# Two cross-attention layers, one differential, one masked, with mixture-of-experts feed-forward

A Trainium2 kernel in raw Bass, and a series of changes to it. Each change is traced through the code, then its result is given.

Each layer normalises the tokens, runs `attend` over 32 batches, projects the result and applies a mixture of experts. In `attend` the five engines run one program each, and every batch takes 12 steps of 125 keys. Queries, keys, mask and maxima sit in three slots of `qstack` and `kstack`, so batch n is scored while batch n+1 is searched for its row maxima and batch n+2 is prepared. The bank `spare_ps` is shared by the uses listed in `where`, and each use waits for the copy-out of the one before it. Ordering between engines in `attend` comes from counting semaphores, and nearly all awaited values are computed from the batch number.

## The inputs

The reference program's inputs, by name, type and shape:

~~~text
x: float32 [32, 56, 128]
ctx_1024: float32 [32, 1500, 128]
mask_BxSxS2_bk1: bool [32, 56, 1500]
g_xattn: float32 [2]
g_ffn: float32 [2]
L0_xattn_Wq: float32 [128, 128]
L0_xattn_Wk: float32 [128, 128]
L0_xattn_Wv: float32 [128, 128]
L0_xattn_Wp: float32 [128, 128]
L0_xattn_bp: float32 [128]
L0_xattn_lq1: float32 [4]
L0_xattn_lk1: float32 [4]
L0_xattn_lq2: float32 [4]
L0_xattn_lk2: float32 [4]
L0_xattn_subln_w: float32 [8]
L0_ffn_router_w: float32 [8, 128]
L0_ffn_router_b: float32 [8]
L0_ffn_w_up: float32 [8, 256, 128]
L0_ffn_w_down: float32 [8, 128, 256]
L0_ffn_shared_w_up: float32 [1, 256, 128]
L0_ffn_shared_w_down: float32 [1, 128, 256]
L1_xattn_Wq: float32 [128, 128]
L1_xattn_bq: float32 [128]
L1_xattn_Wk: float32 [128, 128]
L1_xattn_bk: float32 [128]
L1_xattn_Wv: float32 [128, 128]
L1_xattn_bv: float32 [128]
L1_xattn_Wo: float32 [128, 128]
L1_xattn_bo: float32 [128]
L1_ffn_w12: float32 [8, 512, 128]
L1_ffn_w3: float32 [8, 128, 256]
L1_ffn_gate_w: float32 [8, 128]
~~~

## The kernel

This version passes the check below. Parts that the changes do not touch are left out, as marked.

~~~python
import math
from contextlib import ExitStack
import numpy as np
import concourse.bass as bass
from concourse import mybir
F32 = mybir.dt.float32
F16 = mybir.dt.float16
U8 = mybir.dt.uint8
ALU = mybir.AluOpType
ACT = mybir.ActivationFunctionType
AX = mybir.AxisListType
B, SQ, D, SK = 32, 56, 128, 1500
TOKENS = B * SQ
TT = 2 * SQ
NTT = TOKENS // TT
CH = 4
NCH = NTT // CH
CW = CH * TT
VH, VD = 16, 8
KT = 125
NKT = SK // KT
THIRD = 4
NTHIRD = NKT // THIRD
TK = THIRD * KT
NE = 8
FF = 256
EPS = 1e-5
LAMBDA_INIT = 0.8 - 0.6 * math.exp(-0.3 * 4)
QK_UP = 64.0
EXP_SCALE = 1.0 / (QK_UP * QK_UP)
BIG = 32768.0
SLOTS = 3
class Layer:
    def __init__(self, name, heads, hd, group_dims, masked):
        self.name = name
        self.heads, self.hd = heads, hd
# ... lines 37 to 52 left out
L1 = Layer("L1", 16, 8, 16, True)
def at_least(eng, sem, value):
    if isinstance(value, int) and value <= 0:
        return
    eng.wait_ge(sem, value)
def build(nc, a, out):
    ctx = ExitStack()
    with ctx:
        def sb(name, shape, dt=F32):
            return ctx.enter_context(nc.sbuf_tensor(name, shape, dt))
        def sem(name):
            return ctx.enter_context(nc.semaphore(name))
        score_ps = [ctx.enter_context(nc.psum_tensor(f"score_ps{i}", [128, 2, 512], F32)) for i in range(2)]
        max_ps = [ctx.enter_context(nc.psum_tensor(f"max_ps{i}", [128, 512], F32)) for i in range(2)]
        acc_ps = ctx.enter_context(nc.psum_tensor("acc_ps", [128, 512], F32))
        spare_ps = ctx.enter_context(nc.psum_tensor("spare_ps", [128, 512], F32))
        bank = [score_ps[0][:, 0, :], score_ps[0][:, 1, :], score_ps[1][:, 0, :], score_ps[1][:, 1, :],
                max_ps[0][:, :], max_ps[1][:, :], acc_ps[:, :], spare_ps[:, :]]
        X = sb("X", [TT, NTT, D])
# ... lines 72 to 128 left out
        with nc.Block() as block:
            @block.sync
            def _(sp):
                for dst, src in loads:
                    sp.dma_start(dst, src).then_inc(s_in, 16)
            @block.gpsimd
            def _(pool):
                for i in range(SLOTS):
                    nc.gpsimd.memset(vext[i][:, :, :, :], 0.0).then_inc(s_set, 1)
                pool.wait_ge(s_set, SLOTS)
                for i in range(SLOTS):
                    for h in range(2):
                        nc.gpsimd.memset(vext[i][:, :, :, 16 * h + VD:16 * h + VD + 1], 1.0)
                nc.gpsimd.memset(neg_half[:, :], -0.5)
# ... lines 143 to 160 left out
            def _(act):
                act.wait_ge(s_tanh, 1)
                nc.scalar.activation(lam_s[:, 2:4], lam_s[:, 0:2], ACT.Exp).then_inc(s_tanh, 1)
                nc.scalar.activation(tg[:, :], tg[:, :], ACT.Tanh).then_inc(s_tanh, 1)
        q_dram = nc.dram_tensor("q_parts", (2, D, TOKENS), F16).ap()
        k_dram = nc.dram_tensor("k_parts", (2, D, SK), F16).ap()
        T = dict(nc=nc, a=a, q_dram=q_dram, k_dram=k_dram, sem=sem, bank=bank, score_ps=score_ps, max_ps=max_ps, acc_ps=acc_ps, spare_ps=spare_ps,
                 X=X, XnT=XnT, attnT=attnT, ident=ident, neg_half=neg_half, tg=tg, small=small, kstack=kstack,
# ... lines 169 to 183 left out
        with nc.Block() as block:
            @block.sync
            def _(sp):
                sp.dma_start(out.rearrange("(t p) d -> p t d", p=TT), X[:, :, :]).then_inc(s_out, 16)
                sp.wait_ge(s_out, 16)
def apart(eng):
    eng.nop(nofuse=True)
def chain(eng, s):
    count = [0]
    def link(instruction):
        count[0] += 1
        instruction.then_inc(s, 1)
        eng.wait_ge(s, count[0])
    return link
def carve(words, start, shape):
    n = int(np.prod(shape))
    flat = words[:, 2 * start:2 * (start + n)].bitcast(F32)
    if len(shape) == 1:
        return flat
    if len(shape) == 2:
        return flat.rearrange("p (a b) -> p a b", a=shape[0])
    return flat.rearrange("p (a b c) -> p a b c", a=shape[0], b=shape[1])
def normalise(T, tag, layer):
# ... lines 207 to 226 left out
    MT = 4
    with nc.Block() as block:
        if layer is not None:
            @block.sync
            def _(sp):
                if layer == 1:
                    src = a["mask"].rearrange("(t p) k -> p t k", p=TT)
                    for c in range(NTT // MT):
                        sp.dma_start(mask_row[:, c * MT * SK:(c + 1) * MT * SK].rearrange("p (t k) -> p t k", t=MT),
                                     src[:, MT * c:MT * c + MT, :]).then_inc(s_mask, 16)
                sp.wait_ge(s_qh, NCH)
                sp.dma_start(T["q_dram"][0, :, :], T["qh"][:, :]).then_inc(s_qd, 16)
                sp.wait_ge(s_ql, NCH)
                sp.dma_start(T["q_dram"][1, :, :], T["ql"][:, :]).then_inc(s_qd, 16)
                sp.wait_ge(s_qd, 32)
        @block.vector
        def _(dve):
            link = chain(dve, sem(tag + "_chain"))
            def wide(v):
                return v.unsqueeze(2).to_broadcast([TT, CH, D])
            def first(c):
                x = X[:, CH * c:CH * c + CH, :]
                s = [st[:, k, CH * c:CH * c + CH] for k in range(6)]
                link(nc.vector.reduce_sum(s[0], x, AX.X))
                link(nc.vector.tensor_scalar(s[1], s[0], 1.0 / D, None, ALU.mult))
                link(nc.vector.tensor_tensor(xn[:, CH * c:CH * c + CH, :], x, wide(s[1]), ALU.subtract))
                xm = xn[:, CH * c:CH * c + CH, :]
                link(nc.vector.tensor_tensor(xsq[:, :, :], xm, xm, ALU.mult))
                link(nc.vector.reduce_sum(s[2], xsq[:, :, :], AX.X))
                nc.vector.tensor_scalar(s[3], s[2], 1.0 / D, EPS, ALU.mult, ALU.add).then_inc(s_var, 1)
            def second(c):
                dve.wait_ge(s_rstd, c + 1)
                xm = xn[:, CH * c:CH * c + CH, :]
                nc.vector.tensor_tensor(xm, xm, wide(st[:, 4, CH * c:CH * c + CH]), ALU.mult).then_inc(s_xn, 1)
            for c in range(NCH):
                first(c)
# ... lines 263 to 267 left out
            if layer == 1:
# ... lines 269 to 272 left out
                for c in range(NCH):
# ... lines 274 to 277 left out
                    link(nc.vector.tensor_tensor(dst, ps, bq, ALU.add))
                    nc.vector.tensor_tensor(dst, dst, wide(keep[:, CH * c:CH * c + CH]), ALU.mult).then_inc(s_qs, 1)
            for c in range(NCH):
                dve.wait_ge(s_qh, c + 1)
                nc.vector.tensor_tensor(T["ql"][:, CW * c:CW * c + CW], bank[c][:, 0:CW],
                                        T["qh"][:, CW * c:CW * c + CW], ALU.subtract).then_inc(s_ql, 1)
        @block.gpsimd
        def _(pool):
            for c in range(NCH):
                pool.wait_ge(s_var, c + 1)
                nc.gpsimd.tensor_tensor(st[:, 4, CH * c:CH * c + CH], st[:, 3, CH * c:CH * c + CH],
                                        T["neg_half"][0:TT, 0:CH], ALU.pow).then_inc(s_rstd, 1)
        @block.tensor
        def _(pe):
# ... lines 292 to 305 left out
            for c in range(NCH):
                pe.wait_ge(s_qs, c + 1)
                for t in range(CH):
                    last = nc.tensor.transpose(bank[c][:, TT * t:TT * t + TT], xn[:, CH * c + t, :], ident[0:TT, 0:TT])
                last.then_inc(s_qt, 1)
        @block.scalar
        def _(act):
            for c in range(NCH):
                act.wait_ge(s_xt, c + 1)
                nc.scalar.activation(XnT[:, CW * c:CW * c + CW], bank[c][:, 0:CW], ACT.Copy).then_inc(s_xnt, 1)
            if layer is None:
                return
            if layer == 0:
                for c in range(NCH):
                    act.wait_ge(s_qn, c + 1)
                    nc.scalar.activation(xn[:, CH * c:CH * c + CH, :].rearrange("p t d -> p (t d)"), bank[4 + c][0:TT, :],
                                         ACT.Copy, scale=head_scale).then_inc(s_qs, 1)
            for c in range(NCH):
                act.wait_ge(s_qt, c + 1)
                nc.scalar.activation(T["qh"][:, CW * c:CW * c + CW], bank[c][:, 0:CW], ACT.Copy).then_inc(s_qh, 1)
def attend(T, L):
    nc, a, sem, ident, small = T["nc"], T["a"], T["sem"], T["ident"], T["small"]
    score_ps, max_ps, acc_ps, spare_ps = T["score_ps"], T["max_ps"], T["acc_ps"], T["spare_ps"]
    probs, ctx_in, ctxT, khl, vext = T["probs"], T["ctx_in"], T["ctxT"], T["khl"], T["vext"]
    qrows, mask_in, mask_big, out_sb = T["qrows"], T["mask_in"], T["mask_big"], T["out_sb"]
    max_part, neg_max, max_rows = T["max_part"], T["neg_max"], T["max_rows"]
    turned, rden, heads_out, attn, attn_sq, rms, attn_n = (T[k] for k in ("turned", "rden", "heads_out", "attn", "attn_sq", "rms", "attn_n"))
    layer = 0 if L is L0 else 1
    GD, NG, GC, H = L.group_dims, L.groups, L.group_cols, L.halves
    kstack = [T["kstack"][i][:, 0:NG * SK].rearrange("p (g k) -> p g k", g=NG) for i in range(SLOTS)]
    qstack = [T["qstack"][i][:, 0:L.cols].rearrange("p (g c) -> p g c", g=NG) for i in range(SLOTS)]
    Wk, Wv = small[f"WkT{layer}"], small[f"WvT{layer}"]
    R = L.rows
    S = L.heads // VH
    s_const = sem(L.name + "_constant_rows")
    s_ctx = sem(L.name + "_context_loaded")
    s_mask = sem(L.name + "_mask_loaded")
    s_big = sem(L.name + "_mask_scaled")
    s_ks = [sem(f"{L.name}_kstack_filled{i}") for i in range(SLOTS)]
    s_qr = sem(L.name + "_query_rows_loaded")
    s_kd = sem(L.name + "_keys_stored")
    s_mrow = [sem(f"{L.name}_maximum_rows_filled{i}") for i in range(SLOTS)]
    s_ctxT = sem(L.name + "_ctxT_ready")
    s_kh = sem(L.name + "_key_high_ready")
    s_kl = sem(L.name + "_key_low_ready")
    s_v = sem(L.name + "_values_ready")
    s_qs = sem(L.name + "_qstack_ready")
    s_ready = sem(L.name + "_spare_filled")
    s_turned = sem(L.name + "_turned_output_ready")
    s_rden = sem(L.name + "_reciprocals_ready")
    s_at = sem(L.name + "_attnT_ready")
    s_scores = sem(L.name + "_scores_ready")
    s_exp = sem(L.name + "_probs_ready")
    s_av = sem(L.name + "_weighted_values_done")
    s_piece = sem(L.name + "_max_scores_ready")
    s_red = sem(L.name + "_max_reduced")
    s_neg = sem(L.name + "_negative_max_ready")
    s_mr = sem(L.name + "_max_split")
    s_os = sem(L.name + "_output_copied")
    s_attn = sem(L.name + "_attention_normalised")
    CONST = 16 * SLOTS * NG * (2 if L.masked else 1)
    K_INC = 16 * (3 * NTHIRD + 1 if L.masked else 3 * NG)
    Q_INC = 16 * 3
    M_INC = 32
    LAST = NKT - 1
    prep = [("T", 0), ("K", 0), ("T", 1), ("K", 1), ("T", 2), ("K", 2), ("V", 0), ("V", 1), ("V", 2)]
    if L is L0:
        where = {("T", 0): (0, 0), ("K", 0): (1, 0), ("F", 0): (1, 1), ("T", 1): (2, 0), ("F", 1): (2, 1), ("K", 1): (3, 0),
                 ("T", 2): (4, 0), ("K", 2): (5, 0), ("V", 0): (6, 0), ("V", 1): (7, 0), ("V", 2): (8, 0), ("A", 0): (9, 0),
                 ("M", 0): (9, 1)}
    else:
        where = {("T", 0): (0, 0), ("K", 0): (0, 1), ("T", 1): (1, 0), ("K", 1): (2, 0), ("T", 2): (2, 1), ("K", 2): (3, 1),
                 ("F", 0): (4, 1), ("F", 1): (5, 1), ("V", 0): (6, 1), ("V", 1): (7, 1), ("A", 0): (8, 1), ("V", 2): (9, 0),
                 ("M", 0): (9, 1)}
    per_step = L.pieces // NKT
    AHEAD = 3
    early = AHEAD * per_step
    turnaround = [("F", i) for i in range(L.uses_f)] + [("A", 0)]
    def spare_uses(has_f, has_m, has_p):
        uses = (prep if has_p else []) + (turnaround if has_f else []) + ([("M", 0)] if has_m else [])
        return sorted(uses, key=lambda u: where[u])
    FULL = len(spare_uses(True, True, True))
    PROLOGUE = 2 * len(prep) + 1
    FIRST = PROLOGUE + len(prep) + 1
    LOOPS = (B - 5) // SLOTS
    class At:
        def __init__(self, j, c):
            self.j, self.c = j, c
            self.n = j * SLOTS + c
            self.slot = c % SLOTS
            self.turn = j + c // SLOTS
        def plus(self, d):
            return At(self.j, self.c + d)
    def iterations(eng, body, prologue=None, epilogue=None):
        if prologue:
            prologue()
        body(At(0, 0), PROLOGUE, spare_uses(False, True, True), False, True, True)
        with eng.Fori(0, LOOPS) as j:
            for c in range(1, 1 + SLOTS):
                at = At(j, c)
                body(at, (at.n - 1) * FULL + FIRST, spare_uses(True, True, True), True, True, True)
        before = FIRST + SLOTS * LOOPS * FULL
        for n in range(SLOTS * LOOPS + 1, B):
            has_m, has_p = n + 1 < B, n + 2 < B
            uses = spare_uses(True, has_m, has_p)
            body(At(0, n), before, uses, True, has_m, has_p)
            before += len(uses)
        if epilogue:
            epilogue(before)
    def copied_out(at, kind, i):
        p = at.plus(2)
        return {"T": (s_ctxT, NTHIRD * p.n + i + 1), "K": (s_kl, NTHIRD * p.n + i + 1),
                "V": (s_v, NTHIRD * p.n + i + 1), "M": (s_mr, at.n + 2),
                "F": (s_turned, (at.n - 1) * L.uses_f + i + 1), "A": (s_at, at.n)}[kind]
    def at_step(uses, base, t, side):
        return [(kind, i, base + k) for k, (kind, i) in enumerate(uses) if where[kind, i] == (t, side)]
    def searched(at, t, k):
        if k >= per_step:
            return []
        d, p = (1, early + t * per_step + k) if t < NKT - AHEAD else (2, (t - NKT + AHEAD) * per_step + k)
        return [] if isinstance(at.n, int) and at.n + d >= B else [(at.plus(d), p)]
    with nc.Block() as block:
        @block.sync
        def _(sp):
            for i in range(SLOTS):
                for g in range(NG):
                    sp.dma_start(kstack[i][R - 2:R, g, :], a["ones_rows"]).then_inc(s_const, 16)
                if L.masked:
                    for g in range(NG):
                        sp.dma_start(qstack[i][3 * GD:3 * GD + SQ, g, :], a["big_ident"]).then_inc(s_const, 16)
            sp.wait_ge(s_const, CONST)
            def load(at):
                sp.dma_start(ctx_in[:, :, :],
                             a["ctx"][bass.ds(at.n, 1), :, :].rearrange("b (p t) d -> (b p) t d", t=NKT)).then_inc(s_ctx, 16)
                if L.masked:
                    at_least(sp, s_big, at.n)
                    sp.dma_start(mask_in[:, :], a["mask"][bass.ds(at.n * SQ, SQ), :]).then_inc(s_mask, 16)
            def load_q(at):
                at_least(sp, s_qs, at.n)
                apart(sp)
                for row, part in ((0, 0), (GD, 1), (2 * GD, 0)):
                    sp.dma_start(qrows[row:row + GD, 0:NG, :],
                                 T["q_dram"][part, :, bass.ds(at.n * SQ, SQ)].rearrange("(g r) q -> r g q", g=NG)).then_inc(s_qr, 16)
            def fill_k(at):
                sp.wait_ge(s_kl, NTHIRD * (at.n + 1))
                for g in range(NG):
                    for row, part in ((0, 0), (GD, 0), (2 * GD, 1)):
                        sp.dma_start(kstack[at.slot][row:row + GD, g, :],
                                     khl[GD * g:GD * g + GD, part, :]).then_inc(s_ks[at.slot], 16)
            def fill_mask(at):
                sp.wait_ge(s_big, at.n + 1)
                sp.dma_start(kstack[at.slot][3 * GD:3 * GD + SQ, :, :],
                             mask_big[:, :].unsqueeze(1).to_broadcast([SQ, NG, SK])).then_inc(s_ks[at.slot], 16)
            def fill_k_third(at, i):
                sp.wait_ge(s_kl, NTHIRD * at.n + i + 1)
                apart(sp)
                k = slice(TK * i, TK * i + TK)
                sp.dma_start(T["k_dram"][:, :, k].rearrange("a p k -> p a k"), khl[:, :, k]).then_inc(s_kd, 16)
                sp.wait_ge(s_kd, 16 * (NTHIRD * at.n + i + 1))
                for row, part in ((0, 0), (GD, 0), (2 * GD, 1)):
                    sp.dma_start(kstack[at.slot][row:row + GD, :, k],
                                 T["k_dram"][part, :, k].rearrange("(g r) k -> r g k", g=NG)).then_inc(s_ks[at.slot], 16)
            def fill_m(at):
                sp.wait_ge(s_mr, at.n + 1)
                for part in range(2):
                    row = L.score_rows + part
                    sp.dma_start(T["qstack"][at.slot][row:row + 1, 0:L.cols],
                                 max_rows[0:L.pair_tiles, part, :]).then_inc(s_mrow[at.slot], 16)
            def fill(at, after):
                if L.masked:
                    fill_mask(at)
                    for i in range(NTHIRD - 1):
                        fill_k_third(at, i)
                sp.wait_ge(s_ctxT, NTHIRD * (at.n + 1))
                if after:
                    load(at.plus(1))
                if L.masked:
                    fill_k_third(at, NTHIRD - 1)
                else:
                    fill_k(at)
                if after:
                    load_q(at.plus(1))
            def prologue():
                load(At(0, 0))
                load_q(At(0, 0))
                for n in range(2):
                    fill(At(0, n), True)
                fill_m(At(0, 0))
            def body(at, base, uses, has_f, has_m, has_p):
                if has_p:
                    fill(at.plus(2), not (isinstance(at.n, int) and at.n + 3 >= B))
                if has_m:
                    fill_m(at.plus(1))
            iterations(sp, body, prologue)
        s_chain = sem(L.name + "_normalisation_chain")
        s_high = sem(L.name + "_max_high_ready")
        LINKS = 2 * S + (8 if L is L0 else 0)
        def turned_view(x, h):
            return turned[:, :, 0:256 * S].rearrange("q i (s a j e) -> q i s a j e", s=S, a=2, j=4)[:, :, x, h, :, :]
        @block.gpsimd
        def _(pool):
            sel = small[f"headsel{layer}"]
            def prepare(at):
                prev = at.plus(-1)
                pool.wait_ge(s_qr, Q_INC * (at.n + 1))
                at_least(pool, s_scores, (at.n - 2) * NKT * H)
                nc.gpsimd.tensor_tensor(
                    qstack[at.slot][0:3 * GD, :, :].rearrange("r g (h q) -> r g h q", q=SQ),
                    qrows[0:3 * GD, 0:NG, :].unsqueeze(2).to_broadcast([3 * GD, NG, L.group_heads, SQ]),
                    sel[:, :].unsqueeze(1).unsqueeze(3).to_broadcast([3 * GD, NG, L.group_heads, SQ]), ALU.mult).then_inc(s_qs, 1)
                if L.masked:
                    pool.wait_ge(s_mask, 16 * (at.n + 1))
                    if not (isinstance(at.n, int) and at.n == 0):
                        pool.wait_ge(s_ks[prev.slot], K_INC * (prev.turn + 1))
                    apart(pool)
                    nc.gpsimd.tensor_scalar(mask_big[:, :].rearrange("q (t p) -> q t p", t=NKT),
                                            mask_in[:, :].rearrange("q (p t) -> q t p", t=NKT),
                                            -BIG, None, ALU.mult).then_inc(s_big, 1)
            def finish(n):
                count = [0]
                def link(instruction):
                    count[0] += 1
                    instruction.then_inc(s_chain, 1)
                    pool.wait_ge(s_chain, (n - 1) * LINKS + count[0])
                pool.wait_ge(s_rden, n * 2)
                for h in range(2):
                    for x in range(S):
                        ins = nc.gpsimd.tensor_tensor(
                            heads_out[:, x, :, :].rearrange("q (i j a) d -> q i j a d", i=2, a=2)[:, :, :, h, :],
                            turned_view(x, h)[:, :, :, 16 * h:16 * h + VD],
                            rden[:, h, 0:2 * S, :].rearrange("q (i s) j -> q i s j", i=2)[:, :, x, :].unsqueeze(3).to_broadcast([SQ, 2, 4, VD]),
                            ALU.mult)
                        link(ins)
                if L is L0:
                    apart(pool)
                    link(nc.gpsimd.tensor_scalar(attn[:, :, :], heads_out[:, 1, :, :], T["neg_lam"], None, ALU.mult))
                    link(nc.gpsimd.tensor_tensor(attn[:, :, :], attn[:, :, :], heads_out[:, 0, :, :], ALU.add))
                    link(nc.gpsimd.tensor_tensor(attn_sq[:, :, :], attn[:, :, :], attn[:, :, :], ALU.mult))
                    for w in (4, 2, 1):
                        link(nc.gpsimd.tensor_tensor(attn_sq[:, :, 0:w], attn_sq[:, :, 0:w], attn_sq[:, :, w:2 * w], ALU.add))
                    apart(pool)
                    link(nc.gpsimd.tensor_scalar(rms[:, 0, :], attn_sq[:, :, 0], 1.0 / VD, EPS, ALU.mult, ALU.add))
                    link(nc.gpsimd.tensor_tensor(rms[:, 1, :], rms[:, 0, :], T["neg_half"][0:SQ, 0:VH], ALU.pow))
                    nc.gpsimd.tensor_tensor(attn_n[:, :, :], attn[:, :, :], rms[:, 1, :].unsqueeze(2).to_broadcast([SQ, VH, VD]),
                                            ALU.mult).then_inc(s_attn, 1)
                else:
                    nc.gpsimd.tensor_tensor(attn_n[:, :, :].rearrange("q h d -> q (h d)"),
                                            heads_out[:, 0, :, :].rearrange("q h d -> q (h d)"),
                                            small["bv1"][:, :], ALU.add).then_inc(s_attn, 1)
            def body(at, base, uses, has_f, has_m, has_p):
                if has_p:
                    prepare(at.plus(2))
                if has_f:
                    finish(at.n)
            iterations(pool, body, lambda: (prepare(At(0, 0)), prepare(At(0, 1))), lambda before: finish(B))
        @block.tensor
        def _(pe):
            pe.wait_ge(s_const, CONST)
            def use(at, kind, i, before):
                if before:
                    pe.wait_ge(*copied_out(*before))
                p = at.plus(2)
                if kind == "T":
                    if i == 0:
# ... lines 570 to 573 left out
                if kind == "K":
                    pe.wait_ge(s_ctxT, NTHIRD * p.n + i + 1)
                    nc.tensor.matmul(spare_ps[:, 0:TK], Wk[:, :], ctxT[:, TK * i:TK * i + TK], start=True, stop=True).then_inc(s_ready, 1)
                if kind == "V":
                    for t in range(THIRD):
# ... lines 579 to 581 left out
                if kind == "M":
                    pe.wait_ge(s_neg, at.n + 2)
                    nc.tensor.transpose(spare_ps[0:L.pair_tiles, 0:TT], neg_max[:, 0:L.pair_tiles], ident[0:TT, 0:TT]).then_inc(s_ready, 1)
                if kind == "F":
# ... lines 586 to 595 left out
            def search(at, p):
                u, third = p // NTHIRD, p % NTHIRD
                g = u * TT // GC
                if p == 0:
                    pe.wait_ge(s_ks[at.slot], K_INC * (at.turn + 1))
                    pe.wait_ge(s_qs, at.n + 1)
                at_least(pe, s_red, at.n * L.pieces + p - 1)
                nc.tensor.matmul(max_ps[p % 2][0:TT, 0:TK], T["qstack"][at.slot][0:L.score_rows, TT * u:TT * u + TT],
                                 kstack[at.slot][0:L.score_rows, g, TK * third:TK * third + TK],
                                 start=True, stop=True).then_inc(s_piece, 1)
            def scores(at, t, h):
                number = (at.n * NKT + t) * H + h
                at_least(pe, s_exp, number - 1)
                if t == 0 and h == 0:
                    pe.wait_ge(s_mrow[at.slot], M_INC * (at.turn + 1))
                buf = score_ps[number_parity(t, h)]
                for k in range(L.half_groups):
# ... lines 613 to 615 left out
                    last = nc.tensor.matmul(buf[0:KT, k // per_bank, o:o + GC], kstack[at.slot][0:R, g, KT * t:KT * t + KT],
                                            qstack[at.slot][0:R, g, :], start=True, stop=True)
                last.then_inc(s_scores, 1)
            def number_parity(t, h):
                return (t * H + h) % 2
            def weigh(at, t, i):
                if i == 0:
                    pe.wait_ge(s_exp, (at.n * NKT + t + 1) * H)
                    if t == 0:
                        at_least(pe, s_os, at.n)
                        pe.wait_ge(s_v, NTHIRD * (at.n + 1))
                for j in range(4):
                    u = 4 * i + j
# ... lines 629 to 635 left out
            def prologue():
                before = None
                for n in range(2):
                    for kind, i in prep:
                        use(At(0, n - 2), kind, i, before)
                        before = (At(0, n - 2), kind, i)
                for p in range(L.pieces):
                    search(At(0, 0), p)
                use(At(0, -1), "M", 0, before)
                for p in range(early):
                    search(At(0, 1), p)
            def body(at, base, uses, has_f, has_m, has_p):
                before = (at.plus(-1), "M", 0)
                def step_uses(t, side):
                    nonlocal before
                    for kind, i, _ in at_step(uses, base, t, side):
                        use(at, kind, i, before)
                        before = (at, kind, i)
                def step_search(t, k):
                    for ahead, p in searched(at, t, k):
                        search(ahead, p)
                for t in range(NKT):
                    step_uses(t, 0)
                    for h in range(H):
                        scores(at, t, h)
                        step_search(t, h)
                    for i in range(2):
                        if t:
                            weigh(at, t - 1, i)
                        elif has_f:
                            weigh(at.plus(-1), LAST, i)
                        if i == 0:
                            step_uses(t, 1)
                        step_search(t, H + i)
            def epilogue(base):
                for i in range(2):
                    weigh(At(0, B - 1), LAST, i)
                before = (At(0, B - 1), "A", 0)
                for kind, i in turnaround:
                    use(At(0, B), kind, i, before)
                    before = (At(0, B), kind, i)
            iterations(pe, body, prologue, epilogue)
        @block.scalar
        def _(act):
            def drain(at, kind, i, number):
# ... lines 681 to 684 left out
                if kind == "T":
                    nc.scalar.activation(ctxT[:, TK * i:TK * i + TK], spare_ps[:, 0:TK], ACT.Copy).then_inc(s_ctxT, 1)
                if kind == "K":
                    if i == 0 and not (isinstance(p.n, int) and p.n == 0):
                        prev = p.plus(-1)
                        act.wait_ge(s_ks[prev.slot], K_INC * (prev.turn + 1))
                    if L is L0:
                        nc.scalar.activation(khl[:, 0, TK * i:TK * i + TK], spare_ps[:, 0:TK], ACT.Copy).then_inc(s_kh, 1)
                    else:
                        nc.scalar.activation(khl[:, 0, TK * i:TK * i + TK], spare_ps[:, 0:TK], ACT.Identity,
                                             bias=small["bk1"][:, :]).then_inc(s_kh, 1)
                if kind == "V":
                    nc.scalar.activation(
                        vext[p.slot][:, THIRD * i:THIRD * i + THIRD, :, :].rearrange("k t u (a e) -> k t (u a) e", a=2)[:, :, :, 0:VD],
                        spare_ps[0:KT, :].rearrange("k (t h d) -> k t h d", t=THIRD, d=VD), ACT.Copy).then_inc(s_v, 1)
                if kind == "F":
                    if i == 0 and not (isinstance(at.n, int) and at.n == 1):
# ... lines 702 to 705 left out
            def exps(at, t, h):
                number = (at.n * NKT + t) * H + h
                act.wait_ge(s_scores, number + 1)
                if h == 0:
                    at_least(act, s_av, at.n * NKT + t - 1)
                nc.scalar.activation(probs[t % 2][:, 896 * h:896 * h + 896].rearrange("k (b c) -> k b c", b=2),
                                     score_ps[(t * H + h) % 2][0:KT, :, 0:448], ACT.Exp, scale=EXP_SCALE).then_inc(s_exp, 1)
            def copy_output(n):
                act.wait_ge(s_av, n * NKT)
                nc.scalar.activation(out_sb[:, 0:L.o_cols], acc_ps[:, 0:L.o_cols], ACT.Copy).then_inc(s_os, 1)
            def prologue():
                number = 0
                for n in range(2):
                    for kind, i in prep:
                        drain(At(0, n - 2), kind, i, number)
                        number += 1
            def body(at, base, uses, has_f, has_m, has_p):
                for t in range(NKT):
                    for kind, i, number in at_step(uses, base, t, 0):
                        drain(at, kind, i, number)
                    for h in range(H):
                        exps(at, t, h)
                    if t == 0 and has_f:
                        copy_output(at.n)
                    for kind, i, number in at_step(uses, base, t, 1):
                        drain(at, kind, i, number)
            def epilogue(before):
                copy_output(B)
                for k, (kind, i) in enumerate(turnaround):
                    drain(At(0, B), kind, i, before + k)
            iterations(act, body, prologue, epilogue)
        @block.vector
        def _(dve):
            def drain(at, kind, i, number):
# ... lines 740 to 742 left out
                if kind == "K":
                    p = at.plus(2)
                    dve.wait_ge(s_kh, NTHIRD * p.n + i + 1)
                    if L is L0:
                        nc.vector.tensor_tensor(khl[:, 1, TK * i:TK * i + TK], spare_ps[:, 0:TK],
                                                khl[:, 0, TK * i:TK * i + TK], ALU.subtract).then_inc(s_kl, 1)
                    else:
                        nc.vector.scalar_tensor_tensor(khl[:, 1, TK * i:TK * i + TK], spare_ps[:, 0:TK], small["bk1"][:, :],
                                                       khl[:, 0, TK * i:TK * i + TK], ALU.add, ALU.subtract).then_inc(s_kl, 1)
                if kind == "M":
                    m = at.plus(1)
                    high, low = max_rows[0:L.pair_tiles, 0, :], max_rows[0:L.pair_tiles, 1, :]
                    nc.vector.tensor_scalar(high, spare_ps[0:L.pair_tiles, 0:TT], 1.0 / BIG, None, ALU.mult).then_inc(s_high, 1)
                    dve.wait_ge(s_high, m.n + 1)
                    nc.vector.scalar_tensor_tensor(low, high, -BIG, spare_ps[0:L.pair_tiles, 0:TT],
                                                   ALU.mult, ALU.add).then_inc(s_mr, 1)
            def reciprocals(n):
                dve.wait_ge(s_turned, n * L.uses_f)
                for h in range(2):
                    t5 = turned[:, :, 0:256 * S].rearrange("q i (s a j e) -> q i s a j e", s=S, a=2, j=4)
                    nc.vector.reciprocal(rden[:, h, 0:2 * S, :].rearrange("q (i s) j -> q i s j", i=2),
                                         t5[:, :, :, h, :, 16 * h + VD]).then_inc(s_rden, 1)
            def reduce_piece(at, p):
                if p == 0:
                    at_least(dve, s_neg, at.n)
                dve.wait_ge(s_piece, at.n * L.pieces + p + 1)
                nc.vector.reduce_max(max_part[:, p // NTHIRD, p % NTHIRD:p % NTHIRD + 1], max_ps[p % 2][0:TT, 0:TK],
                                     AX.X).then_inc(s_red, 1)
                if p == L.pieces - 1:
                    dve.wait_ge(s_red, (at.n + 1) * L.pieces)
                    nc.vector.tensor_reduce(neg_max[:, 0:L.pair_tiles], max_part[:, 0:L.pair_tiles, :], AX.X, ALU.max,
                                            negate=True).then_inc(s_neg, 1)
            def prologue():
                number = 0
                for n in range(2):
                    for kind, i in prep:
                        drain(At(0, n - 2), kind, i, number)
                        number += 1
                for p in range(L.pieces):
                    reduce_piece(At(0, 0), p)
                drain(At(0, -1), "M", 0, number)
                for p in range(early):
                    reduce_piece(At(0, 1), p)
            def body(at, base, uses, has_f, has_m, has_p):
                for t in range(NKT):
                    for kind, i, number in at_step(uses, base, t, 0):
                        drain(at, kind, i, number)
                    for k in range(H + 2):
                        if k == H:
                            for kind, i, number in at_step(uses, base, t, 1):
                                drain(at, kind, i, number)
                            if t == where["F", 1][0] + 1 and has_f:
                                reciprocals(at.n)
                        for ahead, p in searched(at, t, k):
                            reduce_piece(ahead, p)
            iterations(dve, body, prologue, lambda before: reciprocals(B))
def project(T, layer):
# ... lines 800 to 802 left out
    with nc.Block() as block:
        @block.tensor
        def _(pe):
            for c in range(NCH):
                for t in range(CH):
                    k = CW * c + TT * t
                    last = nc.tensor.matmul(bank[c][0:TT, D * t:D * t + D], T["attnT"][:, k:k + TT], small[f"WpT{layer}"][:, :],
                                            start=True, stop=True)
                last.then_inc(s_ps, 1)
        @block.vector
        def _(dve):
            for c in range(NCH):
                x = X[:, CH * c:CH * c + CH, :]
                nc.vector.tensor_tensor(x, x, small[f"bp{layer}"][:, :].unsqueeze(1).to_broadcast([TT, CH, D]), ALU.add).then_inc(s_x, 1)
            for c in range(NCH):
                x = X[:, CH * c:CH * c + CH, :]
                dve.wait_ge(s_x, c + 1)
                dve.wait_ge(s_ps, c + 1)
                nc.vector.tensor_tensor(x, bank[c][0:TT, :].rearrange("p (t d) -> p t d", t=CH), x, ALU.add)
def feed_forward(T, layer):
    nc, a, sem, bank, X, XnT, small = T["nc"], T["a"], T["sem"], T["bank"], T["X"], T["XnT"], T["small"]
    NX = NE + 1 if layer == 0 else NE
    UP = FF * (1 if layer == 0 else 2)
    NF = FF // 128
    gated = layer == 1
    UB = 2 if gated else 3
    DB = 2 if gated else 3
    HS = 4 if gated else 6
# ... lines 831 to 854 left out
    with nc.Block() as block:
        @block.sync
        def _(sp):
            sp.dma_start(wup[:, :, :], a[f"wup{layer}"]).then_inc(s_w, 16)
            sp.dma_start(wdn[:, :, :, :], a[f"wdn{layer}"]).then_inc(s_w, 16)
        def before_hidden(c, u):
            return c * NX + (u - HS) // NF + 1
        def steps(eng, body):
            body(0)
            with eng.Fori(1, NCH) as c:
                body(c)
# ... lines 866 to 885 left out
            def down(c, e):
                number = c * NX + e
                pe.wait_ge(s_hid, (number + 1) * NF)
                at_least(pe, s_tmp, number - DB + 1)
                for t in range(CH):
                    for f in range(NF):
                        last = nc.tensor.matmul(bank[4 + e % DB - (0 if gated else 1)][0:TT, D * t:D * t + D],
                                                hidden[(e * NF + f) % HS][:, TT * t:TT * t + TT], wdn[:, e, f, :],
                                                start=f == 0, stop=f == NF - 1)
                last.then_inc(s_dn, 1)
            def chunk(c):
                for e in range(NX):
                    up(c, e)
                    if e:
                        down(c, e - 1)
                down(c, NX - 1)
# ... lines 902 to 906 left out
            def chunk(c):
                for u in range(NX * NF):
                    number = c * (NX * NF) + u
                    act.wait_ge(s_up, number + 1)
                    if gated:
                        at_least(act, s_hid, number - 1)
                        nc.scalar.activation(gate[u % 2][:, :], bank[2 * (u % UB)][:, 0:CW], ACT.Silu).then_inc(s_si, 1)
                    else:
                        if not (isinstance(c, int) and number < HS):
                            act.wait_ge(s_dn, before_hidden(c, u))
                        nc.scalar.activation(hidden[u % HS][:, :], bank[u % UB][:, 0:CW], ACT.Silu).then_inc(s_si, 1)
            steps(act, chunk)
        @block.vector
        def _(dve):
            link = chain(dve, sem(n + "chain"))
            def over(v):
                return v.unsqueeze(2).to_broadcast([TT, NTT, NE])
# ... lines 924 to 949 left out
            def take(c, e):
                number = c * NX + e
                dve.wait_ge(s_dn, number + 1)
                w = comb[:, bass.ds(c * CH, CH), e:e + 1].to_broadcast([TT, CH, D])
                at_least(dve, s_acc, number - DB + 1)
                nc.vector.tensor_tensor(tmp[e % DB][:, :, :],
                                        bank[4 + e % DB - (0 if gated else 1)][0:TT, :].rearrange("p (t d) -> p t d", t=CH),
                                        w, ALU.mult).then_inc(s_tmp, 1)
            def chunk(c):
                for e in range(NX):
                    if gated:
                        for f in range(NF):
# ... lines 962 to 966 left out
                            nc.vector.tensor_tensor(hidden[u % HS][:, :], bank[2 * (u % UB) + 1][:, 0:CW], gate[u % 2][:, :],
                                                    ALU.mult).then_inc(s_hid, 1)
                    if e:
                        take(c, e - 1)
# ... lines 971 to 977 left out
        @block.gpsimd
        def _(pool):
            nc.gpsimd.memset(total[:, :, :], 0.0).then_inc(s_zero, 1)
            pool.wait_ge(s_zero, 1)
            def chunk(c):
                for e in range(NX):
                    number = c * NX + e
                    pool.wait_ge(s_tmp, number + 1)
                    at_least(pool, s_acc, number)
                    apart(pool)
                    k = total[:, bass.ds(c * CH, CH), :]
                    nc.gpsimd.tensor_tensor(k, k, tmp[e % DB][:, :, :], ALU.add).then_inc(s_acc, 1)
            steps(pool, chunk)
def kernel(**inputs):
# ... lines 992 to 994 left out
    arrays = {
# ... lines 996 to 1008 left out
        **{f"headsel{i}": np.tile(np.arange(L.group_dims)[:, None] // L.hd == np.arange(L.group_heads), (3, 1)).astype(np.float32)
           for i, L in enumerate((L0, L1))},
        "ones_rows": np.repeat(np.array([[BIG], [1.0]], np.float16), SK, axis=1),
        "big_ident": np.tile(np.eye(SQ) * BIG, L1.group_heads).astype(np.float16),
# ... lines 1013 to 1016 left out
    for name, array in arrays.items():
        array = np.ascontiguousarray(array)
        feeds[f"in_{name}"] = array
        aps[name] = nc.dram_tensor(f"in_{name}", array.shape, mybir.dt.from_np(array.dtype), kind="ExternalInput").ap()
    out = nc.dram_tensor("result", (TOKENS, D), F32, kind="ExternalOutput").ap()
# ... lines 1022 to 1025 left out
~~~

## The check

Each version is built for the chip and then run in the instruction-level simulator with its race detector on. The run must end, and the outputs must be finite and agree with the reference within bounds. A version can fail by a data race (a PSUM bank conflict among them), a semaphore race, a deadlock, NaN or inf, wrong values, a read of memory that it has not written, or a refusal by the build. The simulator fills memory that was never written with NaN and refuses most reads of bytes that still belong to an earlier tile.

## Change 1, to the kernel above

This one passes the check and is taken as given; a later change starts from it.

~~~diff
--- before.py
+++ after.py
@@ -448,7 +448,14 @@
                                  T["q_dram"][part, :, bass.ds(at.n * SQ, SQ)].rearrange("(g r) q -> r g q", g=NG)).then_inc(s_qr, 16)
             def fill_k(at):
                 sp.wait_ge(s_kl, NTHIRD * (at.n + 1))
-                for g in range(NG):
+                if L.masked:
+                    apart(sp)
+                    sp.dma_start(T["k_dram"].rearrange("a p k -> p a k"), khl[:, :, :]).then_inc(s_kd, 16)
+                    sp.wait_ge(s_kd, 16 * (at.n + 1))
+                    for row, part in ((0, 0), (GD, 0), (2 * GD, 1)):
+                        sp.dma_start(kstack[at.slot][row:row + GD, :, :],
+                                     T["k_dram"][part, :, :].rearrange("(g r) k -> r g k", g=NG)).then_inc(s_ks[at.slot], 16)
+                for g in range(0 if L.masked else NG):
                     for row, part in ((0, 0), (GD, 0), (2 * GD, 1)):
                         sp.dma_start(kstack[at.slot][row:row + GD, g, :],
                                      khl[GD * g:GD * g + GD, part, :]).then_inc(s_ks[at.slot], 16)
~~~

## Change 2, to the kernel above

~~~diff
--- before.py
+++ after.py
@@ -374,8 +374,8 @@
                  ("T", 2): (4, 0), ("K", 2): (5, 0), ("V", 0): (6, 0), ("V", 1): (7, 0), ("V", 2): (8, 0), ("A", 0): (9, 0),
                  ("M", 0): (9, 1)}
     else:
-        where = {("T", 0): (0, 0), ("K", 0): (0, 1), ("T", 1): (1, 0), ("K", 1): (2, 0), ("T", 2): (2, 1), ("K", 2): (3, 1),
-                 ("F", 0): (4, 1), ("F", 1): (5, 1), ("V", 0): (6, 1), ("V", 1): (7, 1), ("A", 0): (8, 1), ("V", 2): (9, 0),
+        where = {("T", 0): (0, 0), ("K", 0): (0, 1), ("T", 1): (1, 1), ("K", 1): (2, 0), ("T", 2): (3, 0), ("K", 2): (3, 1),
+                 ("F", 0): (4, 1), ("F", 1): (5, 0), ("V", 0): (6, 0), ("V", 1): (6, 1), ("V", 2): (7, 1), ("A", 0): (8, 1),
                  ("M", 0): (9, 1)}
     per_step = L.pieces // NKT
     AHEAD = 3
@@ -453,6 +453,8 @@
                         sp.dma_start(kstack[at.slot][row:row + GD, g, :],
                                      khl[GD * g:GD * g + GD, part, :]).then_inc(s_ks[at.slot], 16)
             def fill_mask(at):
+                at_least(sp, s_scores, (at.n - 2) * NKT * H)
+                apart(sp)
                 sp.wait_ge(s_big, at.n + 1)
                 sp.dma_start(kstack[at.slot][3 * GD:3 * GD + SQ, :, :],
                              mask_big[:, :].unsqueeze(1).to_broadcast([SQ, NG, SK])).then_inc(s_ks[at.slot], 16)
@@ -507,12 +509,6 @@
             sel = small[f"headsel{layer}"]
             def prepare(at):
                 prev = at.plus(-1)
-                pool.wait_ge(s_qr, Q_INC * (at.n + 1))
-                at_least(pool, s_scores, (at.n - 2) * NKT * H)
-                nc.gpsimd.tensor_tensor(
-                    qstack[at.slot][0:3 * GD, :, :].rearrange("r g (h q) -> r g h q", q=SQ),
-                    qrows[0:3 * GD, 0:NG, :].unsqueeze(2).to_broadcast([3 * GD, NG, L.group_heads, SQ]),
-                    sel[:, :].unsqueeze(1).unsqueeze(3).to_broadcast([3 * GD, NG, L.group_heads, SQ]), ALU.mult).then_inc(s_qs, 1)
                 if L.masked:
                     pool.wait_ge(s_mask, 16 * (at.n + 1))
                     if not (isinstance(at.n, int) and at.n == 0):
@@ -521,6 +517,12 @@
                     nc.gpsimd.tensor_scalar(mask_big[:, :].rearrange("q (t p) -> q t p", t=NKT),
                                             mask_in[:, :].rearrange("q (p t) -> q t p", t=NKT),
                                             -BIG, None, ALU.mult).then_inc(s_big, 1)
+                pool.wait_ge(s_qr, Q_INC * (at.n + 1))
+                at_least(pool, s_scores, (at.n - 2) * NKT * H)
+                nc.gpsimd.tensor_tensor(
+                    qstack[at.slot][0:3 * GD, :, :].rearrange("r g (h q) -> r g h q", q=SQ),
+                    qrows[0:3 * GD, 0:NG, :].unsqueeze(2).to_broadcast([3 * GD, NG, L.group_heads, SQ]),
+                    sel[:, :].unsqueeze(1).unsqueeze(3).to_broadcast([3 * GD, NG, L.group_heads, SQ]), ALU.mult).then_inc(s_qs, 1)
             def finish(n):
                 count = [0]
                 def link(instruction):
~~~

The change moves several L1 entries of `where`, makes `fill_mask` wait on `s_scores`, and has `prepare` scale the mask before it builds `qstack`. Two things are to be checked: whether `fill_mask` rewrites a slot of `kstack` only after all scores that read it are complete, and whether every wait in the reordered `prepare` and the new `where` can be met by work issued ahead of it.

The slot of batch n was last read by batch n-3. `scores` raises `s_scores` once per `(t, h)`, so the scores of batch n-3 bring it to `(n - 2) * NKT * H`, the very count in `fill_mask`. The Trainium skill's TensorE page states that matmuls complete in program order, so that batch's earlier searches are done too. `fill` calls `fill_mask` before any key third, so every copy into the slot is issued behind this wait. For n up to 2 the count is not positive and the slot has no earlier batch.

In body n, `prepare(at.plus(2))` needs `s_mask`, `s_ks` of batch n+1 and `s_qr`; the sync engine issues all of these in body n-1. Its `s_scores` count, `n * NKT * H`, comes from PE's body n-1, and `fill_mask` for n+2 needs only that count and this `s_big`. In the new `where`, `("K", 2)` stands at `(3, 1)`, before the search of n+2 at step 9. `reciprocals` runs at step 6, after `("F", 1)` at `(5, 0)` and before `("A", 0)` at `(8, 1)`. No wait points at later work.

Verdict: it passes the check.

Result: the version passed the check.

## Change 3, on top of change 1

~~~diff
--- before.py
+++ after.py
@@ -364,19 +364,14 @@
     s_os = sem(L.name + "_output_copied")
     s_attn = sem(L.name + "_attention_normalised")
     CONST = 16 * SLOTS * NG * (2 if L.masked else 1)
-    K_INC = 16 * (3 * NTHIRD + 1 if L.masked else 3 * NG)
+    K_INC = 16 * (3 + 1 if L.masked else 3 * NG)
     Q_INC = 16 * 3
     M_INC = 32
     LAST = NKT - 1
     prep = [("T", 0), ("K", 0), ("T", 1), ("K", 1), ("T", 2), ("K", 2), ("V", 0), ("V", 1), ("V", 2)]
-    if L is L0:
-        where = {("T", 0): (0, 0), ("K", 0): (1, 0), ("F", 0): (1, 1), ("T", 1): (2, 0), ("F", 1): (2, 1), ("K", 1): (3, 0),
-                 ("T", 2): (4, 0), ("K", 2): (5, 0), ("V", 0): (6, 0), ("V", 1): (7, 0), ("V", 2): (8, 0), ("A", 0): (9, 0),
-                 ("M", 0): (9, 1)}
-    else:
-        where = {("T", 0): (0, 0), ("K", 0): (0, 1), ("T", 1): (1, 0), ("K", 1): (2, 0), ("T", 2): (2, 1), ("K", 2): (3, 1),
-                 ("F", 0): (4, 1), ("F", 1): (5, 1), ("V", 0): (6, 1), ("V", 1): (7, 1), ("A", 0): (8, 1), ("V", 2): (9, 0),
-                 ("M", 0): (9, 1)}
+    where = {("T", 0): (0, 0), ("K", 0): (1, 0), ("F", 0): (1, 1), ("T", 1): (2, 0), ("F", 1): (2, 1), ("K", 1): (3, 0),
+             ("T", 2): (4, 0), ("K", 2): (5, 0), ("V", 0): (6, 0), ("V", 1): (7, 0), ("V", 2): (8, 0), ("A", 0): (9, 0),
+             ("M", 0): (9, 1)}
     per_step = L.pieces // NKT
     AHEAD = 3
     early = AHEAD * per_step
@@ -459,48 +454,33 @@
                     for row, part in ((0, 0), (GD, 0), (2 * GD, 1)):
                         sp.dma_start(kstack[at.slot][row:row + GD, g, :],
                                      khl[GD * g:GD * g + GD, part, :]).then_inc(s_ks[at.slot], 16)
-            def fill_mask(at):
-                sp.wait_ge(s_big, at.n + 1)
-                sp.dma_start(kstack[at.slot][3 * GD:3 * GD + SQ, :, :],
-                             mask_big[:, :].unsqueeze(1).to_broadcast([SQ, NG, SK])).then_inc(s_ks[at.slot], 16)
-            def fill_k_third(at, i):
-                sp.wait_ge(s_kl, NTHIRD * at.n + i + 1)
-                apart(sp)
-                k = slice(TK * i, TK * i + TK)
-                sp.dma_start(T["k_dram"][:, :, k].rearrange("a p k -> p a k"), khl[:, :, k]).then_inc(s_kd, 16)
-                sp.wait_ge(s_kd, 16 * (NTHIRD * at.n + i + 1))
-                for row, part in ((0, 0), (GD, 0), (2 * GD, 1)):
-                    sp.dma_start(kstack[at.slot][row:row + GD, :, k],
-                                 T["k_dram"][part, :, k].rearrange("(g r) k -> r g k", g=NG)).then_inc(s_ks[at.slot], 16)
+                if L.masked:
+                    sp.wait_ge(s_big, at.n + 1)
+                    sp.dma_start(kstack[at.slot][3 * GD:3 * GD + SQ, :, :],
+                                 mask_big[:, :].unsqueeze(1).to_broadcast([SQ, NG, SK])).then_inc(s_ks[at.slot], 16)
             def fill_m(at):
                 sp.wait_ge(s_mr, at.n + 1)
                 for part in range(2):
                     row = L.score_rows + part
                     sp.dma_start(T["qstack"][at.slot][row:row + 1, 0:L.cols],
                                  max_rows[0:L.pair_tiles, part, :]).then_inc(s_mrow[at.slot], 16)
-            def fill(at, after):
-                if L.masked:
-                    fill_mask(at)
-                    for i in range(NTHIRD - 1):
-                        fill_k_third(at, i)
-                sp.wait_ge(s_ctxT, NTHIRD * (at.n + 1))
-                if after:
-                    load(at.plus(1))
-                if L.masked:
-                    fill_k_third(at, NTHIRD - 1)
-                else:
-                    fill_k(at)
-                if after:
-                    load_q(at.plus(1))
             def prologue():
                 load(At(0, 0))
                 load_q(At(0, 0))
                 for n in range(2):
-                    fill(At(0, n), True)
+                    sp.wait_ge(s_ctxT, NTHIRD * (n + 1))
+                    load(At(0, n + 1))
+                    load_q(At(0, n + 1))
+                    fill_k(At(0, n))
                 fill_m(At(0, 0))
             def body(at, base, uses, has_f, has_m, has_p):
                 if has_p:
-                    fill(at.plus(2), not (isinstance(at.n, int) and at.n + 3 >= B))
+                    sp.wait_ge(s_ctxT, NTHIRD * (at.n + 3))
+                    if not (isinstance(at.n, int) and at.n + 3 >= B):
+                        load(at.plus(3))
+                    fill_k(at.plus(2))
+                    if not (isinstance(at.n, int) and at.n + 3 >= B):
+                        load_q(at.plus(3))
                 if has_m:
                     fill_m(at.plus(1))
             iterations(sp, body, prologue)
~~~

The change fills `kstack` for L1 through one whole-width `fill_k`, drops the fill by thirds, reorders the sync engine's loads, and gives both layers one `where`. Two things are to be checked: whether the waits in `load`, `load_q` and `fill_k` form no cycle with `prepare`, and whether each masked fill adds exactly `K_INC` to `s_ks` after the slot's last readers are done.

In sync body m the `s_ctxT` wait is met by `("T", 2)` at PE step 4. `load(at.plus(3))` and `load_q(at.plus(3))` wait for `s_big` and `s_qs` at m+3, both raised by `prepare` of batch m+2. That call needs `s_qr` and `s_mask` of batch m+2 and `s_ks` of batch m+1, all issued in sync body m-1, and the scores of batch m-1. `fill_k` needs `s_kl` from `("K", 2)` at step 5, and the search that needs the fill starts at step 9. In the prologue `load(At(0, 2))` waits for `s_big` 2, which needs the loads of batches 0 and 1 and `fill_k(At(0, 0))`, all issued before it. There is no cycle.

A masked fill issues three key copies and one mask copy: 4 * 16 = 64, the new `K_INC`. The group loop is `range(0)`, and `s_kd` gains 16 per batch against `16 * (at.n + 1)`.

The slot's last readers are the scores of batch n-3. `s_kl` at `NTHIRD * (n + 1)` depends on key matmuls that PE issues in body n-2, behind those scores, and matmuls complete in program order.

Verdict: it passes the check.

Result: the version passed the check.

## Change 4, on top of change 3

~~~diff
--- before.py
+++ after.py
@@ -369,9 +369,14 @@
     M_INC = 32
     LAST = NKT - 1
     prep = [("T", 0), ("K", 0), ("T", 1), ("K", 1), ("T", 2), ("K", 2), ("V", 0), ("V", 1), ("V", 2)]
-    where = {("T", 0): (0, 0), ("K", 0): (1, 0), ("F", 0): (1, 1), ("T", 1): (2, 0), ("F", 1): (2, 1), ("K", 1): (3, 0),
-             ("T", 2): (4, 0), ("K", 2): (5, 0), ("V", 0): (6, 0), ("V", 1): (7, 0), ("V", 2): (8, 0), ("A", 0): (9, 0),
-             ("M", 0): (9, 1)}
+    if L is L0:
+        where = {("T", 0): (0, 0), ("K", 0): (1, 0), ("F", 0): (1, 1), ("T", 1): (2, 0), ("F", 1): (2, 1), ("K", 1): (3, 0),
+                 ("T", 2): (4, 0), ("K", 2): (5, 0), ("V", 0): (6, 0), ("V", 1): (7, 0), ("V", 2): (8, 0), ("A", 0): (9, 0),
+                 ("M", 0): (9, 1)}
+    else:
+        where = {("T", 0): (0, 0), ("K", 0): (0, 1), ("T", 1): (1, 0), ("K", 1): (2, 0), ("T", 2): (2, 1), ("K", 2): (3, 1),
+                 ("F", 0): (4, 1), ("F", 1): (5, 1), ("V", 0): (6, 1), ("V", 1): (7, 1), ("A", 0): (8, 1), ("V", 2): (9, 0),
+                 ("M", 0): (9, 1)}
     per_step = L.pieces // NKT
     AHEAD = 3
     early = AHEAD * per_step
~~~

The change gives L1 its own `where` table again, while the whole-width `fill_k` and the sync order stay as they are. Two things are to be checked: whether each use of `spare_ps` in the L1 order starts only after the preceding use is copied out, and whether `fill_k` rewrites a `kstack` slot only after the scores reading it are complete.

The L1 table gives every use its own `(t, side)`, and `spare_uses` sorts by it, so PE, ACT and DVE walk one order: T0, K0, T1, K1, T2, K2, F0, F1, V0, V1, A0, V2, M0. `use` first waits for `copied_out(*before)`. Within each kind the index ascends, so counts such as `NTHIRD * p.n + i + 1` name the right copy. In a full body V2 waits for `s_at` at n, M0 waits for `s_v`, and the next body starts from `("M", 0)`, still last at `(9, 1)`. `reciprocals` moves to step 6, behind `("F", 1)` at `(5, 1)` and ahead of A0 at `(8, 1)`.

`fill_k` of batch n rewrites the slot whose last scores belong to batch n-3. Its wait for `s_kl` at `NTHIRD * (n + 1)` rests on the key matmul at `(3, 1)` of PE body n-2. PE issues the scores of n-3 one body earlier and completes matmuls in program order, so those reads are over. The mask copy also waits for `s_big` at n+1, which `prepare` raises only after `s_scores` reaches `(n - 2) * NKT * H`.

Verdict: it passes the check.

Result: the version passed the check.

## Change 5, to the kernel above

~~~diff
--- before.py
+++ after.py
@@ -489,7 +489,10 @@
                 load(At(0, 0))
                 load_q(At(0, 0))
                 for n in range(2):
-                    fill(At(0, n), True)
+                    sp.wait_ge(s_ctxT, NTHIRD * (n + 1))
+                    load(At(0, n + 1))
+                    load_q(At(0, n + 1))
+                    fill_k(At(0, n))
                 fill_m(At(0, 0))
             def body(at, base, uses, has_f, has_m, has_p):
                 if has_p:
~~~

The change replaces the call of `fill` in the sync prologue by a wait on `s_ctxT`, `load`, `load_q` and `fill_k` for the first two batches. Two things are to be checked: whether the L1 prologue writes every row of `kstack` that is read and adds `K_INC` to `s_ks`, and whether the `s_kd` values awaited later in `fill_k_third` match the stores issued.

For L1, `GD` is 16 and `NG` is 8. For batch 0 `fill_k` issues 8 * 3 = 24 copies, each adding 16 to `s_ks[0]`, in all 384. `K_INC` is 16 * 10 = 160, counted for nine third copies and one mask copy. `fill_k` writes key rows 0 to 47 only; rows 48 to 103 get no mask for batches 0 and 1.

`prepare(At(0, 1))` on Pool waits for `s_ks[0]` at 160, meant as "batch 0 is filled". Up to twenty-four copies can then be in flight on one semaphore. The Trainium skill's DMA page states that copies in flight together fill each other's counts, so different mixtures of increments can make 160. The wait has no single meaning, which is a semaphore race.

`s_kd` is wrong too: the prologue makes no store, while `fill_k_third` of batch 2 awaits 16 * 7 = 112 after one store, 16. That wait stands behind `fill_m(At(0, 0))`. The first search that would read mask rows stands behind `("K", 0)` of batch 1, whose drain awaits the same `s_ks[0]` count, so the semaphore fault is met first.

Verdict: it fails with a semaphore race.

Result: the version failed with a semaphore race.

~~~text
SemaphoreRace: Pool (I-8385) waits for semaphore $192 L1_kstack_filled0 >= 160, which can be met by SP (I-8005) (incremented it to 16), SP (I-8006) (incremented it to 32), SP (I-8007) (incremented it to 48), SP (I-8008) (incremented it to 64), SP (I-8009) (incremented it to 80), SP (I-8010) (incremented it to 96), SP (I-8011) (incremented it to 112), SP (I-8012) (incremented it to 128), SP (I-8013) (incremented it to 144), SP (I-8014) (incremented it to 160) and also by SP (I-8009) (incremented it to 80), SP (I-8010) (incremented it to 96), SP (I-8011) (incremented it to 112), SP (I-8012) (incremented it to 128), SP (I-8013) (incremented it to 144), SP (I-8014) (incremented it to 160), SP (I-8015) (incremented it to 176), SP (I-8016) (incremented it to 192), SP (I-8017) (incremented it to 208), SP (I-8018) (incremented it to 224): on hardware the wait may pass after either.
~~~
